# Re-timing of the first batch's query/key projection, rotation and cutting stages in the static schedule

A Trainium2 kernel in raw Bass, reviewed for correctness before it was run.

## The reference

~~~python
import numpy as np
import jax
import jax.numpy as jnp
def _softmax(x, axis=-1):
    return jax.nn.softmax(x, axis=axis)
def _gelu(x):
    return jax.nn.gelu(x, approximate=True)
def _silu(x):
    return jax.nn.silu(x)
def _sigmoid(x):
    return jax.nn.sigmoid(x)
def _layernorm(x, axis=-1, eps=1e-05):
    m = jnp.mean(x, axis=axis, keepdims=True)
    v = jnp.var(x, axis=axis, keepdims=True)
    return (x - m) / jnp.sqrt(v + eps)
def _scatter_add(tgt, idx, src, axis=0):
    return tgt.at[idx].add(src)
def _segment_sum(src, seg, n):
    return jax.ops.segment_sum(src, seg, n)
kernel_name = 'mk_adaln_d1_jaxref_r8_d72adf'
def setup_inputs(seed: int=0):
    np.random.seed(seed)
    _w = jnp.asarray
    def _L0_attn_setup():
        import jax, jax.numpy as jnp
        import numpy as np
        import math
        N_HEAD = 16
        ROPE_BASE = 10000.0
        def _rope_cos_sin(seq_len, head_dim, dtype):
            half = head_dim // 2
            inv_freq = ROPE_BASE ** (-(jnp.arange(half, dtype=jnp.float32) * 2.0 / head_dim))
            t = jnp.arange(seq_len, dtype=jnp.float32)
            ang = t[:, None] * inv_freq[None, :]
            return (jnp.cos(ang).astype(dtype), jnp.sin(ang).astype(dtype))
        def _apply_rope(x, cos, sin):
            x1 = x[..., 0::2]
            x2 = x[..., 1::2]
            c = cos[None, :, None, :]
            s = sin[None, :, None, :]
            out = jnp.stack([x1 * c - x2 * s, x1 * s + x2 * c], axis=-1)
            return out.reshape(x.shape)
        key = jax.random.key(seed)
        kx, kq, kk, kv, ko = jax.random.split(key, 5)
        B, S, H = (2, 256, 128)
        x = jax.random.normal(kx, (B, S, H), dtype=jnp.float32)
        scale = 0.02
        w_q = jax.random.normal(kq, (H, H), dtype=jnp.float32) * scale
        w_k = jax.random.normal(kk, (H, H), dtype=jnp.float32) * scale
        w_v = jax.random.normal(kv, (H, H), dtype=jnp.float32) * scale
        w_o = jax.random.normal(ko, (H, H), dtype=jnp.float32) * scale
        return {'x': x, 'w_q': w_q, 'w_k': w_k, 'w_v': w_v, 'w_o': w_o}
    _L0_attn_in = _L0_attn_setup()
    def _L0_ffn_setup():
        import jax, jax.numpy as jnp
        import numpy as np
        B, S, D, E = (2, 256, 128, 8)
        key = jax.random.key(seed)
        ks = jax.random.split(key, 5)
        x = jax.random.normal(ks[0], (B, S, D), dtype=jnp.float32)
        router_w = jax.random.normal(ks[1], (E, D), dtype=jnp.float32) * 0.02
        router_b = jnp.zeros((E,), dtype=jnp.float32)
        expert_w = jax.random.normal(ks[2], (E, D, D), dtype=jnp.float32) * 0.02
        expert_b = jnp.zeros((E, D), dtype=jnp.float32)
        return {'x': x, 'router_w': router_w, 'router_b': router_b, 'expert_w': expert_w, 'expert_b': expert_b}
    _L0_ffn_in = _L0_ffn_setup()
    _L0_c = _w((lambda *s: np.random.randn(*s).astype(np.float32) * 0.05)(4, 128))
    _L0_wmod = _w((lambda *s: np.random.randn(*s).astype(np.float32) * 0.05)(128, 6 * 128) * 128 ** (-0.5))
    _d = {'L0_attn_x': _L0_attn_in['x'], 'L0_attn_w_q': _L0_attn_in['w_q'], 'L0_attn_w_k': _L0_attn_in['w_k'], 'L0_attn_w_v': _L0_attn_in['w_v'], 'L0_attn_w_o': _L0_attn_in['w_o'], 'L0_ffn_router_w': _L0_ffn_in['router_w'], 'L0_ffn_router_b': _L0_ffn_in['router_b'], 'L0_ffn_expert_w': _L0_ffn_in['expert_w'], 'L0_ffn_expert_b': _L0_ffn_in['expert_b'], 'L0_c': _L0_c, 'L0_wmod': _L0_wmod}
    _x0 = _d['L0_attn_x']
    _d['L0_attn_x'] = jax.random.normal(jax.random.fold_in(jax.random.key(seed), 1), (4, 512, 128), dtype=_x0.dtype)
    del _x0
    return _d
def reference(L0_attn_x, L0_attn_w_q, L0_attn_w_k, L0_attn_w_v, L0_attn_w_o, L0_ffn_router_w, L0_ffn_router_b, L0_ffn_expert_w, L0_ffn_expert_b, L0_c, L0_wmod):
    def _L0_attn_ref(x, w_q, w_k, w_v, w_o):
        import jax, jax.numpy as jnp
        import numpy as np
        import math
        N_HEAD = 16
        ROPE_BASE = 10000.0
        def _rope_cos_sin(seq_len, head_dim, dtype):
            half = head_dim // 2
            inv_freq = ROPE_BASE ** (-(jnp.arange(half, dtype=jnp.float32) * 2.0 / head_dim))
            t = jnp.arange(seq_len, dtype=jnp.float32)
            ang = t[:, None] * inv_freq[None, :]
            return (jnp.cos(ang).astype(dtype), jnp.sin(ang).astype(dtype))
        def _apply_rope(x, cos, sin):
            x1 = x[..., 0::2]
            x2 = x[..., 1::2]
            c = cos[None, :, None, :]
            s = sin[None, :, None, :]
            out = jnp.stack([x1 * c - x2 * s, x1 * s + x2 * c], axis=-1)
            return out.reshape(x.shape)
        B, S, H = x.shape
        d = H // N_HEAD
        q = (x @ w_q.T).reshape(B, S, N_HEAD, d)
        k = (x @ w_k.T).reshape(B, S, N_HEAD, d)
        v = (x @ w_v.T).reshape(B, S, N_HEAD, d)
        cos, sin = _rope_cos_sin(S, d, x.dtype)
        q = _apply_rope(q, cos, sin)
        k = _apply_rope(k, cos, sin)
        scores = jnp.einsum('bqhd,bkhd->bhqk', q, k) / math.sqrt(d)
        coefs = jax.nn.softmax(scores, axis=-1)
        causal = jnp.tril(jnp.ones((S, S), dtype=bool))
        coefs = jnp.where(causal[None, None], coefs, 0.0)
        out = jnp.einsum('bhqk,bkhd->bqhd', coefs, v).reshape(B, S, H)
        return out @ w_o.T
    def _L0_ffn_ref(x, router_w, router_b, expert_w, expert_b):
        import jax, jax.numpy as jnp
        import numpy as np
        B, S, D, E = (2, 256, 128, 8)
        logits = jnp.einsum('bsd,ed->bse', x, router_w) + router_b
        probs = jax.nn.softmax(logits, axis=-1)
        weights = jnp.max(probs, axis=-1)
        top1 = jnp.argmax(probs, axis=-1)
        y_all = jnp.einsum('bsd,eod->bseo', x, expert_w) + expert_b
        y = jnp.take_along_axis(y_all, top1[:, :, None, None], axis=2)[:, :, 0, :]
        out = y * weights[:, :, None]
        return out
    x = L0_attn_x
    mod = (_silu(L0_c) @ L0_wmod).reshape(L0_c.shape[0], 6, 1, -1)
    sa, ca, ga, sb, cb, gb = (mod[:, 0], mod[:, 1], mod[:, 2], mod[:, 3], mod[:, 4], mod[:, 5])
    ga = (2 * (ga >= 0) - 1) * jnp.maximum(jnp.abs(ga), 0.25)
    gb = (2 * (gb >= 0) - 1) * jnp.maximum(jnp.abs(gb), 0.25)
    h = _layernorm(x, axis=-1) * (1 + ca) + sa
    x = x + ga * _L0_attn_ref(h, L0_attn_w_q, L0_attn_w_k, L0_attn_w_v, L0_attn_w_o)
    h = _layernorm(x, axis=-1) * (1 + cb) + sb
    x = x + gb * _L0_ffn_ref(h, L0_ffn_router_w, L0_ffn_router_b, L0_ffn_expert_w, L0_ffn_expert_b)
    return x
_drawn_inputs = setup_inputs
def setup_inputs(seed=0):
    import zlib
    import numpy as np
    out = dict(_drawn_inputs(seed))
    spreads = {'L0_ffn_router_b': (0.0, 0.8), 'L0_ffn_expert_b': (0.0, 0.8)}
    factors = {'L0_attn_w_q': 8.0,
     'L0_attn_w_k': 8.0,
     'L0_attn_w_v': 8.0,
     'L0_attn_w_o': 8.0,
     'L0_ffn_router_w': 5.634,
     'L0_ffn_expert_w': 5.547,
     'L0_c': 4.985,
     'L0_wmod': 5.177}
    for name, (base, spread) in spreads.items():
        noise = np.random.default_rng([zlib.crc32(name.encode()), seed]).standard_normal(out[name].shape)
        drawn = base * np.exp(spread * noise) if base else spread * noise
        out[name] = jnp.asarray(drawn.astype(out[name].dtype))
    for name, factor in factors.items():
        out[name] = (out[name] * factor).astype(out[name].dtype)
    return out
~~~

## The kernel before

This version passed the check below.

Parts that the change does not touch are left out, as marked.

~~~python
from contextlib import ExitStack
import concourse.bass as bass
from concourse import mybir
F32 = mybir.dt.float32
BF16 = mybir.dt.bfloat16
ALU = mybir.AluOpType
ACT = mybir.ActivationFunctionType
AX_X = mybir.AxisListType.X
B, S, D = 4, 512, 128
H, HD, E = 16, 8, 8
P = 128
NT = S // P
G = 4
UB = H // G
NU = B * UB
TU = G * NT
TILES = NU * TU
PARTS = 3
ROWS = PARTS * PARTS * HD
PAD = 96
MROW = 96
SLOT = 2 * HD
EPS = 1e-5
SUMMED = 2
BANKS = ((0,), (1,), (2, 3))
TB = G * len(BANKS)
TILE_ORDER = (0, 2, 1, 3)
ST_LAG = 26
PV_LAG = ST_LAG + TU + 1
PV_STEPS = 11
def first_query(j):
    return P * min(j, SUMMED)
def place(j, q):
    return (S - P) * j + q
def bank_step(s):
    n, i = divmod(s, NT)
    return n * len(BANKS) + i if i < len(BANKS) and 0 <= n < NU * G else None
def schedule():
    at = {e: {} for e in ("pe", "act", "dve", "pool", "sp")}
    def put(step, batch, part, **stage):
        for engine, name in stage.items():
            for one in ([name] if isinstance(name, str) else name):
                at[engine].setdefault(step, []).append((one, batch, part))
    period = TILES // B
    for b in range(B):
        r = period * (b - 1) + 9 if b else -40
        put(r - 3, b, 0, dve="ln_stats")
        put(r - 2, b, 0, pool="ln_scale")
        put(r, b, 0, act="ln_apply")
        put(r + 3, b, 0, pe="x_turn")
        put(r + 4, b, 0, act="h_make")
        for n, p in enumerate((5, 7, 13, 15)):
            if b:
                put(r + p, b, n, pe="project")
                put(r + p + 1, b, n, dve="rotate")
            else:
                put(r + 5, b, n, pe="project_first", dve="rotate_first")
        cutter = "pool" if b else "dve"
        for x, o in ((0, 9), (1, 17 if b else 9)):
            put(r + o, b, x, **{cutter: "rope_add"})
            put(r + o + 1, b, x, act="part_one")
            put(r + o + 2, b, x, **{cutter: "rest_one"})
            put(r + o + 3, b, x, act="part_two")
            put(r + o + 4, b, x, **{cutter: "part_three"})
            o = o + 7 if b else o + 1
            queue = "sp" if b or x == 0 else "pool"
            for n, name in enumerate(LOADS):
                put(r + o + 2 * n, b, x, **{queue: name})
        v = r + 37 if b else r + 17
        put(v, b, 0, pe="project_v")
        put(v + 1, b, 0, act="v_make")
    put(-42, 0, 0, dve="silu")
    put(-41, 0, 0, dve="modulation")
    put(-38, 0, 0, pe="gate_make")
    put(-36, 0, 1, pe="gate_make")
    for g in range(2):
        put(-20, 0, g, dve="gate")
    for u in range(NU):
        s = TU * (u + 1)
        put(s, u, 0, pool="max_split")
        put(s + 4, u, 0, pe="max_turn")
        put(s + 4, u, 0, act="max_copy")
        put(s + 4, u, 0, sp="max_load")
    for b in range(B):
        e = period * b
        for w in range(2):
            o = e + TU + PV_LAG + PV_STEPS + 2 * TU * w
            put(o, b, w, act="o_copy")
            put(o + 2, b, w, pe="o_turn")
            put(o + 3, b, w, dve="o_norm")
        o += 4
        put(o, b, 0, pe="n_turn")
        put(o + 1, b, 0, act="n_copy")
        put(o + 2, b, 0, pe="out_project")
        put(o + 3, b, 0, dve="residual")
        put(o + 4, b, 1, dve="ln_stats")
        put(o + 5, b, 1, pool="ln_scale")
        put(o + 7, b, 1, act="ln_apply")
        put(o + 12, b, 1, pe="x_turn")
        put(o + 13, b, 1, act="h_make")
        put(o + 14, b, 0, pe="route")
        put(o + 15, b, 0, act="route_copy")
        put(o + 16, b, 0, pe="route_turn")
        put(o + 17, b, 0, dve="logits")
        put(o + 18, b, 0, act="route_exp")
        put(o + 19, b, 0, dve="choose")
        put(o + 22, b, 0, pe="choice_turn")
        put(o + 23, b, 0, act="choice_copy")
        o = e + 2 * period
        for x, p in enumerate((2, 6, 10, 18, 26, 28, 30, 32)):
            put(o + p, b, x, pe="spread")
            put(o + p + 1, b, x, dve="mask")
            if x == 0:
                put(o + p, b, 0, pe="bias")
            else:
                put(o + p, b, x - 1, pe="expert")
        put(o + p + 2, b, E - 1, pe="expert")
        put(o + p + 3, b, 0, dve="finish", sp="store")
    return at
FILLS = ("x_turn", "project", "project_v", "max_turn", "o_turn", "n_turn", "out_project", "route",
         "route_turn", "choice_turn", "spread")
CUTS = ("rope_add", "rest_one", "part_three")
LOADS = ("load_one", "load_two", "load_three")
def fill_numbers(pe_stages):
    n, order = {}, 0
    for step in sorted(pe_stages):
        for stage in pe_stages[step]:
            if stage[0] in FILLS:
                n[stage] = order
                order += 1
    return n
def numbers(stages, name):
    n = {}
    for step in sorted(stages):
        for stage in stages[step]:
            if stage[0] == name:
                n[stage[1:]] = len(n)
    return n
def reuse(act_stages, fill):
    read_by = {"ln_apply": "x_turn", "o_copy": "o_turn"}
    before, free = None, {}
    for step in sorted(act_stages):
        for stage in act_stages[step]:
            if stage[0] in read_by:
                if before:
                    free[stage] = fill[before] + 1
                before = (read_by[stage[0]], *stage[1:])
    return free
def adaln_block(nc, x, cT, wmod, w_qk, w_v, w_o, rope, ident, identb, kpad, w_route, b_route, ranks,
                w_experts, b_experts, out):
    at = schedule()
    fill = fill_numbers(at["pe"])
    ln_no = numbers(at["act"], "ln_apply")
    xn_free = reuse(at["act"], fill)
    first, last = min(min(v) for v in at.values()), max(max(v) for v in at.values())
    steps = range(first, last + 1)
    with ExitStack() as ctx:
        def sb(name, shape, dt=F32):
            return ctx.enter_context(nc.sbuf_tensor(name, shape, dt))
        def psum(name):
            return ctx.enter_context(nc.psum_tensor(name, [P, 512], F32))
        def sem(name):
            return ctx.enter_context(nc.semaphore(name))
        ident_s = sb("ident_s", [P, P])
        identb_s = sb("identb_s", [P, P], BF16)
        rope_s = sb("rope_s", [P, 4, S])
        wqk_s = sb("wqk_s", [P, 4, P])
        wv_s = sb("wv_s", [P, P])
        wog = sb("wog", [P, B, P])
        wr_s = sb("wr_s", [P, 32])
        br_s = sb("br_s", [P, E])
        ranks_s = sb("ranks_s", [P, E])
        we_s = sb("we_s", [P, E, P])
        be_s = sb("be_s", [P, NT * P])
        ones_w = sb("ones_w", [P, 2, 32])
        minus_half = sb("minus_half", [P, NT])
        c_s = sb("c_s", [P, B])
        c_e = sb("c_e", [P, B])
        silu = sb("silu", [P, B])
        modc = sb("modc", [P, 4, B])
        gate = sb("gate", [P, B * D])
        xs = sb("xs", [P, B, NT, D])
        stats = sb("stats", [P, NT, 6])
        mv = sb("mv", [P, NT, 2])
        lnw = sb("lnw", [P, 3, NT])
        xn = sb("xn", [P, NT, D])
        osum = xn[:, :, :].rearrange("p j d -> p (j d)")
        hT = sb("hT", [P, 2, S])
        rot = sb("rot", [P, 2, S])
        qk = sb("qk", [P, S])
        part = sb("part", [P, 2, PARTS, S], BF16)
        qrows = sb("qrows", [P, 2, H * S], BF16)
        krows = sb("krows", [P, 2, H * S], BF16)
        vals = sb("vals", [P, 2, NT, H, 32])
        negmax = sb("negmax", [P, 2, TU])
        mrest = sb("mrest", [P, TU])
        mparts = sb("mparts", [P, 2, PARTS, TU], BF16)
        mturned = sb("mturned", [PARTS * TU, 2, P], BF16)
        probs = sb("probs", [P, 2, G, place(NT - 1, S)])
        wmod_s = probs[:, 1, 0, 0:6 * D]
        wo_s = probs[:, 1, 1, 0:P]
        upper = sb("upper", [P, G, S])
        dsum = sb("dsum", [P, 2, 2, NT, 8])
        den = sb("den", [P, NT, 8])
        rden = sb("rden", [P, NT, 8])
        on = sb("on", [P, NT, 2, 8, HD])
        onT = sb("onT", [P, S])
        gate_a = onT
        lgT = sb("lgT", [P, P])
        choiceT = lgT
        lg = sb("lg", [P, 4, NT, E])
        rsmall = sb("rsmall", [P, 4, NT])
        choice = sb("choice", [P, NT, 32])
        choiceb = sb("choiceb", [P, NT, E], BF16)
        hm = sb("hm", [P, 2, S])
        s_ps = [psum(f"s_ps{i}") for i in range(3)]
        t_ps = [psum(f"t_ps{i}") for i in range(2)]
        o_ps, y_ps, side = psum("o_ps"), psum("y_ps"), psum("side")
        sideb = side[:, :].bitcast(BF16)
        first_banks = (s_ps[0], s_ps[1], s_ps[2], t_ps[1])
        side4 = side[:, :].rearrange("p (j c) -> p j c", j=NT)
        in_x = [sem(f"in_x{b}") for b in range(B)]
        in_c, in_mod, in_ident, in_qk, in_rope, in_v = (
            sem(n) for n in ("in_c", "in_mod", "in_ident", "in_qk", "in_rope", "in_v"))
        in_wo, in_pad, in_moe = sem("in_wo"), sem("in_pad"), sem("in_moe")
        rows_in = [[sem(f"{n}rows_in{i}") for i in range(2)] for n in "qk"]
        first_k_in = sem("first_k_in")
        max_in = [sem(f"max_in{i}") for i in range(2)]
        stored = sem("stored")
        c_exp, silu_done, mod_made, modc_done, gate_done = (
            sem(n) for n in ("c_exp", "silu_done", "mod_made", "modc_done", "gate_done"))
        fixed_set = sem("fixed_set")
        ln_stats_done, ln_scaled, xn_done = sem("ln_stats_done"), sem("ln_scaled"), sem("xn_done")
        side_full, side_read = sem("side_full"), sem("side_read")
        roped, one_done, rest_done, two_done, three_done = (
            sem(n) for n in ("roped", "one_done", "rest_done", "two_done", "three_done"))
        s_full, max_done, max_parts = (sem(n) for n in ("s_full", "max_done", "max_parts"))
        t_full, exp_done, masked, upper_used, pv_done = (
            sem(n) for n in ("t_full", "exp_done", "masked", "upper_used", "pv_done"))
        o_copied = sem("o_copied")
        lg_done, lg_exp, chosen, weighed = (sem(n) for n in ("lg_done", "lg_exp", "chosen", "weighed"))
        first_made = sem("first_made")
        summed, dsum_set = sem("summed"), sem("dsum_set")
        experts_done, y_read, y_done = sem("experts_done"), sem("y_read"), sem("y_done")
        dve_chain, pool_chain = sem("dve_chain"), sem("pool_chain")
        def sums_to(n):
            return n // NT * SUMMED + sum(j < SUMMED for j in TILE_ORDER[:n % NT + 1])
        def unit(n):
            return n // TU, n % TU // NT, TILE_ORDER[n % NT]
        def diagonal(u, g):
            a = probs[:, u % 2, g, 0:P]
            return bass.AP(a.tensor, a.offset, [a.ap[0], [place(1, P) - place(0, 0), NT], [1, P]])
        def load(queue, b, xq, i):
            rows = (qrows, krows)[xq]
            queue.wait_ge((one_done, two_done, three_done)[i], 2 * b + xq + 1)
            if b >= 2:
                queue.wait_ge(t_full, TB * UB * (b - 1))
            for j in range(PARTS):
                r = HD * (PARTS * i + j if xq == 0 else PARTS * j + i)
                queue.dma_start(rows[r:r + HD, b % 2, :], part[:, xq, i, :]).then_inc(loaded(b, xq)[0], 16)
        def loaded(b, x):
            if (b, x) == (0, 1):
                return first_k_in, 16 * PARTS * PARTS
            return rows_in[x][b % 2], 16 * PARTS * PARTS * (b // 2 + (1 if x == 0 or b % 2 else 0))
        def cut_buffers(b, x):
            return (upper[:, 0:2, :], upper[:, 2, :]) if b == 0 and x == 1 else (rot, qk[:, :])
        def cut(engine, name, b, x):
            turned, whole = cut_buffers(b, x)
# ... lines 269 to 317 left out
        def _(pe):
# ... lines 319 to 331 left out
            def side_stage(stage):
# ... lines 333 to 341 left out
                if name == "gate_make":
# ... lines 343 to 347 left out
                    mm.then_inc(mod_made, 1)
                if name == "project_first":
                    pe.wait_ge(in_qk, 16)
                    pe.wait_ge(side_read, fill["x_turn", b, 0] + 1)
# ... lines 352 to 412 left out
            def score(n):
# ... lines 414 to 419 left out
                if n >= 3:
                    if unit(n - 3)[2] < SUMMED:
                        pe.wait_ge(summed, sums_to(n - 3))
                    else:
                        pe.wait_ge(max_done, n - 2)
                pe.matmul(s_ps[n % 3][:, :], qrows[0:PAD, b % 2, h * S + j * P:h * S + (j + 1) * P],
# ... lines 426 to 578 left out
        def _(dve):
# ... lines 580 to 584 left out
            def side_stage(stage):
# ... lines 586 to 596 left out
                if name == "gate":
# ... lines 598 to 609 left out
                    dve.wait_ge(gate_done, p + 1)
                if name == "rotate_first":
                    dve.wait_ge(in_rope, 16)
                    dve.wait_ge(first_made, p + 1)
# ... lines 614 to 768 left out
def kernel(L0_attn_x, L0_attn_w_q, L0_attn_w_k, L0_attn_w_v, L0_attn_w_o, L0_ffn_router_w, L0_ffn_router_b,
# ... lines 770 to 774 left out
    def by_dim(w, swap):
        t = np.asarray(w).reshape(H, HD, D).transpose(2, 1, 0)
        return (t[:, [1, 0, 3, 2, 5, 4, 7, 6]] if swap else t).reshape(D, D)
    w_qk = np.stack([by_dim(L0_attn_w_q, 0), by_dim(L0_attn_w_q, 1), by_dim(L0_attn_w_k, 0),
                     by_dim(L0_attn_w_k, 1)], axis=1)
# ... lines 780 to 791 left out
    for d in range(HD):
        signed = sin[:, d // 2] if d % 2 else -sin[:, d // 2]
        for n, table in enumerate((cos[:, d // 2], signed)):
            rope[d, :, n] = table / np.sqrt(np.float32(HD))
# ... lines 796 to 809 left out
    for name, a in arrays.items():
        a = np.ascontiguousarray(a)
        held[f"in_{name}"] = a
        args.append(nc.dram_tensor(f"in_{name}", a.shape, mybir.dt.from_np(a.dtype), kind="ExternalInput").ap())
    args.append(nc.dram_tensor("out_0", (B, S, D), F32, kind="ExternalOutput").ap())
# ... lines 815 to 818 left out
~~~

## The change

The first batch has no earlier work to hide behind, so its four projections and rotations used to sit together in one step. The change spreads them over several steps, two apart, so that the query side can move on to its rope addition and bf16 cutting while the key projections are still being made. The key side's cutting stages and row loads start one step later than the query's, so the two chains interleave on VectorE and ScalarE.

~~~diff
--- before.py
+++ after.py
@@ -53,11 +53,11 @@
             if b:
                 put(r + p, b, n, pe="project")
                 put(r + p + 1, b, n, dve="rotate")
             else:
-                put(r + 5, b, n, pe="project_first", dve="rotate_first")
+                put(r + 5 + 2 * n, b, n, pe="project_first", dve="rotate_first")
         cutter = "pool" if b else "dve"
-        for x, o in ((0, 9), (1, 17 if b else 9)):
+        for x, o in ((0, 9), (1, 17 if b else 10)):
             put(r + o, b, x, **{cutter: "rope_add"})
             put(r + o + 1, b, x, act="part_one")
             put(r + o + 2, b, x, **{cutter: "rest_one"})
             put(r + o + 3, b, x, act="part_two")
~~~

## The check

The check is the build for the chip, then a run in the instruction-level simulator with its race detector on. The run must end, and the outputs must be finite and agree with the reference within bounds. The ways it can end:

A. it passes
B. a data race: two accesses to the same memory (SBUF, PSUM or DRAM) that nothing orders, a PSUM bank conflict among them
C. a semaphore race: a wait that different increments can meet, or an increment or clear that is not ordered with a wait and can change what the wait sees
D. deadlock or hang: instructions wait on each other for ever, whether the build finds the cycle, the simulator stops, or the run times out
E. NaN or inf turns up in an output or on the way
F. wrong values: finite, but they differ from the reference by more than the check allows
G. a read of memory that was never written or still holds another tile's data, or an access out of bounds
H. the build refuses the kernel: no space, an operand or instruction that the hardware rules do not allow, or a check of the builder such as low-precision accumulation
I. the chip stops the program with an error

## The review, before the run

**Step numbers for b = 0** (`r = -40`)

- `put(r + 5 + 2 * n, ...)` places `project_first` and `rotate_first` for n = 0, 1, 2, 3 at steps -35, -33, -31 and -29.
- `rope_add` goes on `dve` at `r + o`. That is -31 for x = 0 and -30 for x = 1.
- Within one step, stages keep the order of their `put` calls, and the projection loop runs before the cut loop.

The visible schedule therefore gives this VectorE order: rotate 0, rotate 1, rotate 2, rope_add 0, rope_add 1, rotate 3, rest_one 0, rest_one 1, part_three 0, part_three 1.

**Least trusted place: rope_add for x = 1 against rotate 3**

`w_qk` is stacked as q, q swapped, k, k swapped, so n = 2 and n = 3 are the two key terms. For later batches the projections are at +5, +7, +13, +15 and the adds at +9 and +17, which confirms that pairing. Key `rope_add` needs both n = 2 and n = 3. It now comes at -30, one step before `rotate_first` n = 3 at -29. In the old version all four rotations were at -35, before either add.

`cut_buffers(0, 1)` returns `upper[:, 0:2, :]` as `turned` and `upper[:, 2, :]` as `whole`. Rotate 2 should fill `upper[:, 0, :]` and rotate 3 `upper[:, 1, :]`. At rope_add 1 the second plane has had no writer. `upper` is a separate tensor, and its attention-mask use belongs to the main loop, after these negative steps. No aliasing with another initialised tensor is shown.

The simulator's fill for unwritten memory is NaN, so `whole` becomes NaN. It is then cut into bf16 parts, loaded into `krows`, and multiplied into every score of batch 0.

**Could a wait stop it first?**

The body of `cut` is not shown. If rope_add waited for a fixed count that only rotate 3 can reach, VectorE would block on itself. The visible semaphore list has no counter for completed first rotations. `first_made` is what the rotation waits on (`dve.wait_ge(first_made, p + 1)`), so it counts the PE side. `side_read` is numbered from `FILLS`, which omits `project_first`. The likely guard is `dve_chain`, counted as code is emitted, and that would cover only the rotations already emitted. A hang is possible but less likely.

**Could the race detector report first?**

Rotate 3 writes `upper[:, 1, :]` after rope_add 1 read it. This is a write-after-read on one in-order engine, perhaps with no wait between. A strict detector could object, but the bad read comes earlier.

**Checked and found safe**

- Query side: rotate 0 and rotate 1 (-35, -33) precede rope_add 0 at -31. `rot` and `qk` are separate from the key's buffers.
- `first_made`: PE issues n = 0..3 in order at the same steps, so each wait for `p + 1` has its own producer.
- PSUM: `first_banks` gives each projection its own bank. Rotate 3 still precedes the key's later cuts on VectorE, and scores cannot start before those rows load.
- ScalarE order: part_one 0, part_one 1, part_two 0, part_two 1 at -30, -29, -28, -27. The relative order is unchanged.
- Loads: query on `sp` at -30, -28, -26; key on `pool` at -29, -27, -25. Each waits for its `one_done`, `two_done` or `three_done` count of `2 * b + xq + 1`. Counts per trip are unchanged.
- `fill` numbering: `project_first` is not in `FILLS`, and no `FILLS` stage moves, so `side_full` and `side_read` targets stay the same.
- Shapes, dtypes and SBUF space are untouched. Batches 1 to 3 keep their steps.

The fault gives NaN rather than a finite error, because the missing plane was never written. An explicit uninitialised-read report is the nearest alternative.

Chances: A 2%, B 11%, C 1%, D 12%, E 52%, F 4%, G 17%, H 1%, I 0%.

Forecast: E

## The result

The version read memory that it had not written, or went out of bounds.

~~~text
RuntimeError: Attempt to read data for sbuf tensor upper (id: 41) accessed memory that's uninitialized
~~~

## The repair

A later version passed the same check. Against the failing version:

~~~diff
--- before.py
+++ after.py
@@ -48,21 +48,21 @@
         put(r - 2, b, 0, pool="ln_scale")
         put(r, b, 0, act="ln_apply")
         put(r + 3, b, 0, pe="x_turn")
         put(r + 4, b, 0, act="h_make")
         for n, p in enumerate((5, 7, 13, 15)):
             if b:
                 put(r + p, b, n, pe="project")
                 put(r + p + 1, b, n, dve="rotate")
             else:
-                put(r + 5 + 2 * n, b, n, pe="project_first", dve="rotate_first")
+                put(r + (5, 6, 8, 8)[n], b, n, pe="project_first", dve="rotate_first")
         cutter = "pool" if b else "dve"
-        for x, o in ((0, 9), (1, 17 if b else 10)):
+        for x, o in ((0, 9), (1, 17)) if b else ((0, 7), (1, 8)):
             put(r + o, b, x, **{cutter: "rope_add"})
             put(r + o + 1, b, x, act="part_one")
             put(r + o + 2, b, x, **{cutter: "rest_one"})
             put(r + o + 3, b, x, act="part_two")
             put(r + o + 4, b, x, **{cutter: "part_three"})
             o = o + 7 if b else o + 1
             queue = "sp" if b or x == 0 else "pool"
             for n, name in enumerate(LOADS):
                 put(r + o + 2 * n, b, x, **{queue: name})
~~~

## Why

**The fault.** The edited line `put(r + 5 + 2 * n, b, n, pe="project_first", dve="rotate_first")` spreads the four first rotations from step -35 to step -29. The edited tuple `(1, 17 if b else 10)` delays the key's `rope_add` by only one step, from +9 to +10. The last rotation now lies behind its reader.

For b = 0, `r` is -40, which gives these VectorE steps:

| Stage | Before | Failing | Repaired |
|---|---|---|---|
| rotate_first 0 | -35 | -35 | -35 |
| rotate_first 1 | -35 | -33 | -34 |
| rotate_first 2 | -35 | -31 | -32 |
| rotate_first 3 | -35 | -29 | -32 |
| rope_add 0 | -31 | -31 | -33 |
| rope_add 1 | -31 | -30 | -32 |

The stacking of `w_qk` (query, query swapped, key, key swapped) makes n = 2 and n = 3 the key's two terms. The key's `rope_add` must therefore follow both. In the failing version it runs at -30, and rotation 3 comes at -29.

`cut_buffers(0, 1)` returns `(upper[:, 0:2, :], upper[:, 2, :])`, so the key side of batch 0 works in `upper`. When the key's `rope_add` runs, rotation 2 has been issued and rotation 3 has not. Half of the pair has had no writer. The simulator reports just that tensor: `Attempt to read data for sbuf tensor upper (id: 41) accessed memory that's uninitialized`. The query side uses `rot` and `qk`, and its two rotations (-35, -33) both precede its add at -31. That fits `upper` being the tensor named.

No visible wait catches this. The wait on `first_made` in `rotate_first`, `dve.wait_ge(first_made, p + 1)`, holds a rotation until the TensorEngine has made its input. It does not hold `rope_add` until the rotation has been issued. Producer and reader share one engine, so the schedule fixes the order in which they are issued.

**The repair.** `put(r + (5, 6, 8, 8)[n], ...)` places rotations 2 and 3 at -32. `((0, 7), (1, 8))` places the key's `rope_add` at -32 too. In that shared step the order of the `put` calls decides: the projection loop appends both rotations before the cut loop appends `rope_add`. Both terms of the key are then issued before they are added. The repair restores producer before reader, so it cures the fault and does not merely silence the check. The run of the repaired version passed.

One part of the repair is not needed for this fault: bringing rotation 1 forward to +6 shortens the query chain, whose order was already right. With the key's add at +8, the query's add has to come forward from +9, because the load waits, `2 * b + xq + 1`, count the query's stage before the key's. Rewriting the tuple as a conditional expression leaves batches 1 to 3 at +9 and +17 as before. The cut and load stages after the add shift with it by the same offsets.

A smaller edit would keep the two-step spacing and put the key's add at +11. It would share step -29 with rotation 3 and stand behind it in put order (not run).

**Not settled.** The message names neither the instruction nor the plane. The bodies of `rotate_first` and `rope_add` are left out, so the plane that rotation 3 fills is inferred from `upper[:, 0:2, :]`. Whether the race detector would also have objected to rotation 3 writing after the read is not shown.

## On a chip

Yes: by the order in the code, the key's rope_add for batch 0 would read whatever bytes that part of `upper` held, and batch 0's keys and scores would be wrong. The Trainium skill's page "TensorE: Matmul & The Clock Gate" says VectorE's queue is strict FIFO, so rotation 3 would not move ahead by itself. That this would pass without an error on the chip is not shown by any run.

## The review in hindsight

The review found the cause. Its VectorE order puts "rope_add 1, rotate 3" in that sequence, and it states that "at rope_add 1 the second plane has had no writer". It named `upper` through `cut_buffers(0, 1)`, and the tool named the same tensor.

It then chose E over G, at 52% against 17%. The step that went wrong is "The simulator's fill for unwritten memory is NaN, so `whole` becomes NaN", followed by the path through `krows` into the scores. That assumes the read itself is allowed and that the first report comes from a later value. The run stopped at the read. The review's own trace already held a read of never-written memory as the first bad event, and every NaN it predicted lay downstream of that event. The question was how the version fails first, so the earliest event should have carried the forecast.

The exact plane, `upper[:, 1, :]`, was also an inference. The printed code supports only that the pair of planes is the key's `turned` buffer.

## What to carry to other kernels

When a static schedule is re-timed, write the new step of every producer beside the step of each reader, per engine. A producer spread as `5 + 2 * n` ends at its largest n, and a reader that needs that last one must come after it. If both run on one engine and share a step, check the order in which the stages are appended, and check separately that the reader waits for the producer to complete. When a trace ends in a VectorE read of SBUF memory with no writer, expect this simulator's report at that read, as here, rather than at the values that would follow from it.
